# Attention stage: unsplit value projection on TensorE, reordered split-precision products, and more rounds per loop pass

A Trainium2 kernel in raw Bass, reviewed for correctness before it was run.

## The reference

~~~python
import numpy as np
import jax
import jax.numpy as jnp
def _softmax(x, axis=-1):
    return jax.nn.softmax(x, axis=axis)
def _gelu(x):
    return jax.nn.gelu(x, approximate=True)
def _silu(x):
    return jax.nn.silu(x)
def _sigmoid(x):
    return jax.nn.sigmoid(x)
def _layernorm(x, axis=-1, eps=1e-05):
    m = jnp.mean(x, axis=axis, keepdims=True)
    v = jnp.var(x, axis=axis, keepdims=True)
    return (x - m) / jnp.sqrt(v + eps)
def _scatter_add(tgt, idx, src, axis=0):
    return tgt.at[idx].add(src)
def _segment_sum(src, seg, n):
    return jax.ops.segment_sum(src, seg, n)
kernel_name = 'mk_rec_standalone_d1_rec_r8_7784cc'
def setup_inputs(seed: int=0):
    np.random.seed(seed)
    _w = jnp.asarray
    def _rec_inputs():
        import jax
        import jax.numpy as jnp
        _rk = jax.random.key(seed)
        r_dense_input = jax.random.uniform(jax.random.fold_in(_rk, 1), (2048, 13), jnp.float32, 0.0, 0.999986)
        r_sparse_input = jnp.stack([jax.random.randint(jax.random.fold_in(jax.random.fold_in(_rk, 2), 0), (2048,), 0, 1250, jnp.int32), jax.random.randint(jax.random.fold_in(jax.random.fold_in(_rk, 2), 1), (2048,), 0, 9996, jnp.int32), jax.random.randint(jax.random.fold_in(jax.random.fold_in(_rk, 2), 2), (2048,), 0, 1250, jnp.int32), jax.random.randint(jax.random.fold_in(jax.random.fold_in(_rk, 2), 3), (2048,), 0, 1250, jnp.int32), jax.random.randint(jax.random.fold_in(jax.random.fold_in(_rk, 2), 4), (2048,), 0, 1250, jnp.int32), jax.random.randint(jax.random.fold_in(jax.random.fold_in(_rk, 2), 5), (2048,), 0, 1250, jnp.int32), jax.random.randint(jax.random.fold_in(jax.random.fold_in(_rk, 2), 6), (2048,), 0, 9999, jnp.int32), jax.random.randint(jax.random.fold_in(jax.random.fold_in(_rk, 2), 7), (2048,), 0, 1250, jnp.int32), jax.random.randint(jax.random.fold_in(jax.random.fold_in(_rk, 2), 8), (2048,), 0, 1250, jnp.int32), jax.random.randint(jax.random.fold_in(jax.random.fold_in(_rk, 2), 9), (2048,), 1, 1250, jnp.int32), jax.random.randint(jax.random.fold_in(jax.random.fold_in(_rk, 2), 10), (2048,), 1, 9998, jnp.int32), jax.random.randint(jax.random.fold_in(jax.random.fold_in(_rk, 2), 11), (2048,), 2, 1250, jnp.int32), jax.random.randint(jax.random.fold_in(jax.random.fold_in(_rk, 2), 12), (2048,), 0, 9999, jnp.int32), jax.random.randint(jax.random.fold_in(jax.random.fold_in(_rk, 2), 13), (2048,), 1, 9998, jnp.int32), jax.random.randint(jax.random.fold_in(jax.random.fold_in(_rk, 2), 14), (2048,), 0, 1250, jnp.int32), jax.random.randint(jax.random.fold_in(jax.random.fold_in(_rk, 2), 15), (2048,), 0, 1250, jnp.int32), jax.random.randint(jax.random.fold_in(jax.random.fold_in(_rk, 2), 16), (2048,), 2, 9999, jnp.int32), jax.random.randint(jax.random.fold_in(jax.random.fold_in(_rk, 2), 17), (2048,), 1, 1250, jnp.int32), jax.random.randint(jax.random.fold_in(jax.random.fold_in(_rk, 2), 18), (2048,), 1, 1250, jnp.int32), jax.random.randint(jax.random.fold_in(jax.random.fold_in(_rk, 2), 19), (2048,), 1, 1250, jnp.int32), jax.random.randint(jax.random.fold_in(jax.random.fold_in(_rk, 2), 20), (2048,), 0, 1250, jnp.int32), jax.random.randint(jax.random.fold_in(jax.random.fold_in(_rk, 2), 21), (2048,), 1, 1250, jnp.int32), jax.random.randint(jax.random.fold_in(jax.random.fold_in(_rk, 2), 22), (2048,), 0, 1250, jnp.int32), jax.random.randint(jax.random.fold_in(jax.random.fold_in(_rk, 2), 23), (2048,), 1, 1250, jnp.int32), jax.random.randint(jax.random.fold_in(jax.random.fold_in(_rk, 2), 24), (2048,), 2, 1250, jnp.int32), jax.random.randint(jax.random.fold_in(jax.random.fold_in(_rk, 2), 25), (2048,), 2, 1250, jnp.int32)], axis=1)
        return (r_dense_input, r_sparse_input)
    r_dense_input, r_sparse_input = _rec_inputs()
    def _L0_rec_setup():
        import jax, jax.numpy as jnp
        import numpy as np
        B = 1024
        N_DENSE = 13
        N_SPARSE = 26
        FEAT_NUM = 1250
        E = 64
        H = 8
        ATT_LAYERS = 3
        IN_DIM = (N_DENSE + N_SPARSE) * E
        HIDDEN = [IN_DIM, 1024, 512, 256]
        def _dnn(x, ws, bs):
            for w, b in zip(ws, bs):
                x = jax.nn.relu(x @ w.T + b)
            return x
        def _interact(x, wq, wv, wr):
            b, f, e = x.shape
            d = e // H
            q = jnp.einsum('bfe,oe->bfo', x, wq).reshape(b, f, H, d)
            v = jnp.einsum('bfe,oe->bfo', x, wv).reshape(b, f, H, d)
            scores = jnp.einsum('bihd,bjhd->bhij', q, q) / d ** 0.5
            attn = jax.nn.softmax(scores, axis=-1)
            out = jnp.einsum('bhij,bjhd->bihd', attn, v).reshape(b, f, e)
            return jax.nn.relu(out + jnp.einsum('bfe,oe->bfo', x, wr))
        key = jax.random.key(seed)
        ks = iter(jax.random.split(key, 40))
        s = 0.02
        inp = {'dense_input': jax.random.uniform(next(ks), (B, N_DENSE), dtype=jnp.float32), 'sparse_input': jax.random.randint(next(ks), (B, N_SPARSE), 0, FEAT_NUM, dtype=jnp.int32).astype(jnp.int64), 'dense_embed': jax.random.normal(next(ks), (N_DENSE, E), dtype=jnp.float32) * s, 'sparse_embed': jax.random.normal(next(ks), (N_SPARSE, FEAT_NUM, E), dtype=jnp.float32) * s, 'lin_w': jax.random.normal(next(ks), (1, IN_DIM), dtype=jnp.float32) * s, 'lin_b': jnp.zeros((1,), dtype=jnp.float32)}
        for pre in ('dnn', 'att_dnn'):
            for i in range(3):
                inp[f'{pre}_w{i}'] = jax.random.normal(next(ks), (HIDDEN[i + 1], HIDDEN[i]), dtype=jnp.float32) * s
                inp[f'{pre}_b{i}'] = jnp.zeros((HIDDEN[i + 1],), dtype=jnp.float32)
            inp[f'{pre}_out_w'] = jax.random.normal(next(ks), (1, HIDDEN[-1]), dtype=jnp.float32) * s
            inp[f'{pre}_out_b'] = jnp.zeros((1,), dtype=jnp.float32)
        inp['att_wq'] = jax.random.normal(next(ks), (ATT_LAYERS, E, E), dtype=jnp.float32) * s
        inp['att_wv'] = jax.random.normal(next(ks), (ATT_LAYERS, E, E), dtype=jnp.float32) * s
        inp['att_wr'] = jax.random.normal(next(ks), (ATT_LAYERS, E, E), dtype=jnp.float32) * s
        return inp
    _L0_rec_all = _L0_rec_setup()
    _L0_rec_in = {k: v for k, v in _L0_rec_all.items() if k in ('dense_embed', 'sparse_embed', 'lin_w', 'lin_b', 'dnn_w0', 'dnn_b0', 'dnn_w1', 'dnn_b1', 'dnn_w2', 'dnn_b2', 'dnn_out_w', 'dnn_out_b', 'att_dnn_w0', 'att_dnn_b0', 'att_dnn_w1', 'att_dnn_b1', 'att_dnn_w2', 'att_dnn_b2', 'att_dnn_out_w', 'att_dnn_out_b', 'att_wq', 'att_wv', 'att_wr')}
    del _L0_rec_all
    return {'r_dense_input': r_dense_input, 'r_sparse_input': r_sparse_input, 'L0_rec_dense_embed': _L0_rec_in['dense_embed'], 'L0_rec_sparse_embed': _L0_rec_in['sparse_embed'], 'L0_rec_lin_w': _L0_rec_in['lin_w'], 'L0_rec_lin_b': _L0_rec_in['lin_b'], 'L0_rec_dnn_w0': _L0_rec_in['dnn_w0'], 'L0_rec_dnn_b0': _L0_rec_in['dnn_b0'], 'L0_rec_dnn_w1': _L0_rec_in['dnn_w1'], 'L0_rec_dnn_b1': _L0_rec_in['dnn_b1'], 'L0_rec_dnn_w2': _L0_rec_in['dnn_w2'], 'L0_rec_dnn_b2': _L0_rec_in['dnn_b2'], 'L0_rec_dnn_out_w': _L0_rec_in['dnn_out_w'], 'L0_rec_dnn_out_b': _L0_rec_in['dnn_out_b'], 'L0_rec_att_dnn_w0': _L0_rec_in['att_dnn_w0'], 'L0_rec_att_dnn_b0': _L0_rec_in['att_dnn_b0'], 'L0_rec_att_dnn_w1': _L0_rec_in['att_dnn_w1'], 'L0_rec_att_dnn_b1': _L0_rec_in['att_dnn_b1'], 'L0_rec_att_dnn_w2': _L0_rec_in['att_dnn_w2'], 'L0_rec_att_dnn_b2': _L0_rec_in['att_dnn_b2'], 'L0_rec_att_dnn_out_w': _L0_rec_in['att_dnn_out_w'], 'L0_rec_att_dnn_out_b': _L0_rec_in['att_dnn_out_b'], 'L0_rec_att_wq': _L0_rec_in['att_wq'], 'L0_rec_att_wv': _L0_rec_in['att_wv'], 'L0_rec_att_wr': _L0_rec_in['att_wr']}
def reference(r_dense_input, r_sparse_input, L0_rec_dense_embed, L0_rec_sparse_embed, L0_rec_lin_w, L0_rec_lin_b, L0_rec_dnn_w0, L0_rec_dnn_b0, L0_rec_dnn_w1, L0_rec_dnn_b1, L0_rec_dnn_w2, L0_rec_dnn_b2, L0_rec_dnn_out_w, L0_rec_dnn_out_b, L0_rec_att_dnn_w0, L0_rec_att_dnn_b0, L0_rec_att_dnn_w1, L0_rec_att_dnn_b1, L0_rec_att_dnn_w2, L0_rec_att_dnn_b2, L0_rec_att_dnn_out_w, L0_rec_att_dnn_out_b, L0_rec_att_wq, L0_rec_att_wv, L0_rec_att_wr):
    import jax
    import jax.numpy as jnp
    def _L0_rec_ref(dense_input, sparse_input, dense_embed, sparse_embed, lin_w, lin_b, dnn_w0, dnn_b0, dnn_w1, dnn_b1, dnn_w2, dnn_b2, dnn_out_w, dnn_out_b, att_dnn_w0, att_dnn_b0, att_dnn_w1, att_dnn_b1, att_dnn_w2, att_dnn_b2, att_dnn_out_w, att_dnn_out_b, att_wq, att_wv, att_wr):
        import jax, jax.numpy as jnp
        import numpy as np
        B = 1024
        N_DENSE = 13
        N_SPARSE = 26
        FEAT_NUM = 1250
        E = 64
        H = 8
        ATT_LAYERS = 3
        IN_DIM = (N_DENSE + N_SPARSE) * E
        HIDDEN = [IN_DIM, 1024, 512, 256]
        def _dnn(x, ws, bs):
            for w, b in zip(ws, bs):
                x = jax.nn.relu(x @ w.T + b)
            return x
        def _interact(x, wq, wv, wr):
            b, f, e = x.shape
            d = e // H
            q = jnp.einsum('bfe,oe->bfo', x, wq).reshape(b, f, H, d)
            v = jnp.einsum('bfe,oe->bfo', x, wv).reshape(b, f, H, d)
            scores = jnp.einsum('bihd,bjhd->bhij', q, q) / d ** 0.5
            attn = jax.nn.softmax(scores, axis=-1)
            out = jnp.einsum('bhij,bjhd->bihd', attn, v).reshape(b, f, e)
            return jax.nn.relu(out + jnp.einsum('bfe,oe->bfo', x, wr))
        b = dense_input.shape[0]
        dense_part = dense_input[:, :, None] * dense_embed[None]
        sparse_part = sparse_embed[jnp.arange(N_SPARSE)[None, :], sparse_input]
        all_input = jnp.concatenate([dense_part, sparse_part], axis=1).reshape(b, -1)
        linear_out = all_input @ lin_w.T + lin_b
        dnn_out = _dnn(all_input, (dnn_w0, dnn_w1, dnn_w2), (dnn_b0, dnn_b1, dnn_b2))
        dnn_out = dnn_out @ dnn_out_w.T + dnn_out_b
        att = all_input.reshape(b, -1, E)
        for i in range(ATT_LAYERS):
            att = _interact(att, att_wq[i], att_wv[i], att_wr[i])
        att_flat = att.reshape(b, -1)
        att_out = _dnn(att_flat, (att_dnn_w0, att_dnn_w1, att_dnn_w2), (att_dnn_b0, att_dnn_b1, att_dnn_b2))
        att_out = att_out @ att_dnn_out_w.T + att_dnn_out_b
        return jax.nn.sigmoid(linear_out + dnn_out + att_out).squeeze()
    y = _L0_rec_ref(r_dense_input, r_sparse_input, L0_rec_dense_embed, L0_rec_sparse_embed, L0_rec_lin_w, L0_rec_lin_b, L0_rec_dnn_w0, L0_rec_dnn_b0, L0_rec_dnn_w1, L0_rec_dnn_b1, L0_rec_dnn_w2, L0_rec_dnn_b2, L0_rec_dnn_out_w, L0_rec_dnn_out_b, L0_rec_att_dnn_w0, L0_rec_att_dnn_b0, L0_rec_att_dnn_w1, L0_rec_att_dnn_b1, L0_rec_att_dnn_w2, L0_rec_att_dnn_b2, L0_rec_att_dnn_out_w, L0_rec_att_dnn_out_b, L0_rec_att_wq, L0_rec_att_wv, L0_rec_att_wr)
    return y
_drawn_inputs = setup_inputs
def setup_inputs(seed=0):
    import zlib
    import numpy as np
    out = dict(_drawn_inputs(seed))
    spreads = {'L0_rec_dnn_b0': (0.0, 0.8),
     'L0_rec_dnn_b1': (0.0, 0.8),
     'L0_rec_dnn_b2': (0.0, 0.513),
     'L0_rec_att_dnn_b0': (0.0, 0.8),
     'L0_rec_att_dnn_b1': (0.0, 0.8),
     'L0_rec_att_dnn_b2': (0.0, 0.8)}
    factors = {'r_dense_input': 8.0,
     'L0_rec_dense_embed': 8.0,
     'L0_rec_sparse_embed': 7.446,
     'L0_rec_lin_w': 7.617,
     'L0_rec_dnn_w0': 8.0,
     'L0_rec_dnn_w1': 8.0,
     'L0_rec_dnn_w2': 8.0,
     'L0_rec_dnn_out_w': 2.699,
     'L0_rec_att_dnn_w0': 8.0,
     'L0_rec_att_dnn_w1': 64.0,
     'L0_rec_att_dnn_w2': 8.0,
     'L0_rec_att_dnn_out_w': 8.0,
     'L0_rec_att_wq': 8.0,
     'L0_rec_att_wv': 8.0,
     'L0_rec_att_wr': 8.0}
    for name, (base, spread) in spreads.items():
        noise = np.random.default_rng([zlib.crc32(name.encode()), seed]).standard_normal(out[name].shape)
        drawn = base * np.exp(spread * noise) if base else spread * noise
        out[name] = jnp.asarray(drawn.astype(out[name].dtype))
    for name, factor in factors.items():
        out[name] = (out[name] * factor).astype(out[name].dtype)
    return out
~~~

## The kernel before

This version passed the check below.

Parts that the change does not touch are left out, as marked.

~~~python
from contextlib import ExitStack
import numpy as np
import concourse.bass as bass
from concourse import mybir
F32 = mybir.dt.float32
F32R = mybir.dt.float32r
I32 = mybir.dt.int32
ALU = mybir.AluOpType
ACT = mybir.ActivationFunctionType
AX_X = mybir.AxisListType.X
P = 128
E = 64
H = 8
D = 8
HALVES = 2
QUADS = 4
LAYERS = 3
PACK = 3
LANES = 4
GROUPS = 8
CHUNK = GROUPS * PACK
STREAMS = 3
STEP = STREAMS * CHUNK
ROUNDS = 2
BEHIND = 2 * CHUNK
BATCH = 256
def constants(F):
    T = PACK * F
    p = np.arange(P)
    lane = (p // D) % LANES
    c = {}
    c["ident"] = np.eye(P)
    c["same_sample"] = (lane[:, None] == lane[None, :]) & (lane[:, None] < PACK)
    c["is_sample"] = lane[:, None] == np.arange(PACK)[None, :]
    c["minus_diag"] = -1.0 * ((p % F)[:, None] == np.arange(F)[None, :])
    ones = (p // F)[:, None] == (p // F)[None, :]
    c["ones_block"] = ones
    sample = p // F
    v = np.zeros((P, D))
    for s in range(PACK):
        v[:, s] = sample == s
    v[:, PACK] = sample == 0
    c["sum_columns"] = v
    return {k: np.ascontiguousarray(a, dtype=np.float32) for k, a in c.items()}
def build_kernel(nc, a, out):
    B = a["dense"].shape[0]
    ND, NS = a["dense"].shape[1], a["sparse"].shape[1]
    F = ND + NS
    K0 = F * E
    TILES = B // P
    STEPS = -(-B // STEP)
    x_dram = nc.dram_tensor("x_rows", ((STEPS + 1) * STEP, K0), F32, kind="Internal").ap()
    att_dram = nc.dram_tensor("att_rows", (STEPS * STEP + BEHIND, K0), F32, kind="Internal").ap()
    with ExitStack() as whole:
        sb = lambda name, shape, dt=F32: whole.enter_context(nc.sbuf_tensor(name, shape, dt))
        sem = lambda name: whole.enter_context(nc.semaphore(name))
        lin_sum = sb("lin_sum", [P, TILES])
        dnn_sum = sb("dnn_sum", [P, TILES])
        att_sum = sb("att_sum", [P, TILES])
        ident = sb("ident", [P, P])
        def clear(sems):
            with nc.Block() as block:
# ... lines 63 to 71 left out
                def _(dve):
                    for s in sems[2::4]:
                        dve.sem_clear(s)
                @block.tensor
                def _(pe):
                    for s in sems[3::4]:
# ... lines 78 to 82 left out
def dnn_stage(nc, sem, a, pre, rows_dram, first_row, total, ident, clear, lin_sum):
    gathers = lin_sum is not None
    B, ND = a["dense"].shape
    NS = a["sparse"].shape[1]
    ROWS = a["table"].shape[0] // NS
    K0, H1 = a[pre + "_w0"].shape
    H2, H3 = a[pre + "_w1"].shape[1], a[pre + "_w2"].shape[1]
    TILES = B // P
    KC = -(-K0 // P)
    KL = K0 - (KC - 1) * P
    KH = KC // 2
    HI, LO = 0, 1
    PRODUCTS = ((HI, HI), (LO, HI), (HI, LO))
    Q = BATCH // P
    BATCHES = B // BATCH
    TILES1, TILES2, TILES3 = H1 // P, H2 // P, H3 // P
    with ExitStack() as ctx:
        sb = lambda name, shape, dt=F32: ctx.enter_context(nc.sbuf_tensor(f"{pre}_{name}", shape, dt))
        psum = lambda name, shape: ctx.enter_context(nc.psum_tensor(f"{pre}_{name}", shape, F32))
# ... lines 102 to 104 left out
        w3 = sb("w3_sb", [P, TILES3])
        biases = [sb(f"b{n}_sb", [P, w // P]) for n, w in enumerate((H1, H2, H3))]
        x = sb("x", [P, Q, K0])
        xT = sb("xT", [P, 2, KC, BATCH], F32R)
# ... lines 109 to 131 left out
        if gathers:
# ... lines 133 to 155 left out
            GATHER = 16 * NS
# ... lines 157 to 172 left out
        BIASES = REST = 48
# ... lines 174 to 203 left out
        LIN_STEPS = 2 * KC
# ... lines 205 to 216 left out
        def turn_rows(pe, n, pair):
            if pair >= 3:
                pe.wait_ge(copied, pair - 2)
            for c in (2 * pair, 2 * pair + 1):
                k = P if c < KC - 1 else KL
                for q in range(Q):
# ... lines 223 to 227 left out
                    last = nc.tensor.transpose(psT[0:k, pair % 3, c % 2, q * P:(q + 1) * P],
                                               x[:, q, c * P:c * P + k], ident[:])
            last.then_inc(turned, 1)
        def parts_of(pair):
            if pair < KH - 1:
                return ((P, slice(2 * pair, 2 * pair + 2), slice(0, 2)),)
            return tuple((k, slice(2 * pair + c, 2 * pair + c + 1), slice(c, c + 1)) for c, k in enumerate((P, KL)))
        def high_rows(act, pair):
            act.wait_ge(turned, pair + 1)
            for k, to, c in parts_of(pair):
                last = nc.scalar.activation(xT[0:k, HI, to, :], psT[0:k, pair % 3, c, :], ACT.Copy)
            last.then_inc(x_hi, 1)
        def low_rows(dve, pair):
            dve.wait_ge(x_hi, pair + 1)
            for k, to, c in parts_of(pair):
                last = nc.vector.tensor_tensor(xT[0:k, LO, to, :], psT[0:k, pair % 3, c, :],
                                               xT[0:k, HI, to, :].bitcast(F32), ALU.subtract)
            last.then_inc(copied, 1)
        def pad_weights():
            nc.gpsimd.memset(w0[KL:P, KC - 1, :], 0.0).then_inc(pad_set, 1)
        PIECES = 2 * TILES1
# ... lines 249 to 251 left out
        def high_piece(act, i):
            act.wait_ge(w0_in[i % PIECES // 2], 32)
            nc.scalar.activation(w_part[:, i % 2, HI], raw_piece(i), ACT.Copy).then_inc(w_hi, 1)
        def low_piece(i):
            nc.vector.tensor_tensor(w_part[:, i % 2, LO], raw_piece(i), w_part[:, i % 2, HI].bitcast(F32),
                                    ALU.subtract).then_inc(w_ready, 1)
        def body(n, last_turn):
# ... lines 259 to 263 left out
            with nc.Block() as block:
# ... lines 265 to 276 left out
                def _(pe):
                    for i in range(PIECES):
# ... lines 279 to 283 left out
                        for c in range(j * KH, (j + 1) * KH):
                            k = KL if c == KC - 1 else P
                            for m, (wp, xp) in enumerate(PRODUCTS):
                                last = nc.tensor.matmul(ps[:, t % 4, :], w_part[0:k, i % 2, wp, c - j * KH, :],
                                                        xT[0:k, xp, c, :], start=(c == 0 and m == 0),
                                                        stop=(c == KC - 1 and m == 2))
                        last.then_inc(product if j else half_done, 1)
                    tile = TILES1
                    for layer, w, kc, tiles in ((1, w1, TILES1, TILES2), (2, w2, TILES2, TILES3)):
                        src = h[layer - 1]
                        for t in range(tiles):
# ... lines 295 to 302 left out
                            for c in range(kc):
                                last = nc.tensor.matmul(ps[:, tile % 4, :], w[:, c, t * P:(t + 1) * P],
                                                        src[:, c, :], start=(c == 0), stop=(c == kc - 1))
                            last.then_inc(product, 1)
                            tile += 1
                    if gathers:
                        linear_sum(pe)
                    pe.wait_ge(relued, tile)
                    for q in range(Q):
                        for c in range(TILES3):
                            last = nc.tensor.matmul(psY[:, 0, q:q + 1], h[2][:, c, q * P:(q + 1) * P], w3[:, c:c + 1],
                                                    start=(c == 0), stop=(c == TILES3 - 1))
                    last.then_inc(y_done, 1)
                @block.scalar
                def _(act):
                    def relu(layer, tile, t):
                        act.wait_ge(product, tile + 1)
                        nc.scalar.activation(h[layer][:, t, :], ps[:, tile % 4, :], ACT.Relu,
                                             bias=biases[layer][:, t:t + 1]).then_inc(relued, 1)
                    act.wait_ge(biases_in, BIASES)
                    for i in range(2, PIECES + ahead):
# ... lines 324 to 361 left out
        if gathers:
            with nc.Block() as block:
                @block.sync
                def _(sp):
# ... lines 366 to 372 left out
                    for row in pieces:
                        count = min(P, rows_dram.shape[0] - row)
                        sp.dma_start(rows_dram[row:row + count, :], x[0:count, 0, :]).then_inc(zeros_stored, 16)
                    sp.wait_ge(zeros_stored, 16 * len(pieces))
                @block.scalar
                def _(act):
# ... lines 379 to 399 left out
            with nc.Block() as block:
# ... lines 401 to 404 left out
                def _(sp):
                    load_embed(sp)
                    store_rows(sp, 0)
                @block.tensor
                def _(pe):
                    for pair in range(KH):
# ... lines 411 to 425 left out
        else:
            with nc.Block() as block:
# ... lines 428 to 431 left out
                def _(act):
# ... lines 433 to 435 left out
                        high_piece(act, i)
                    for pair in range(KH):
                        high_rows(act, pair)
                @block.tensor
                def _(pe):
                    for pair in range(KH):
                        turn_rows(pe, 0, pair)
                @block.gpsimd
                def _(pool):
                    pad_weights()
                @block.vector
                def _(dve):
                    for i in range(2):
                        dve.wait_ge(w_hi, i + 1)
                        low_piece(i)
                    for pair in range(KH):
                        low_rows(dve, pair)
        clear(sems)
        if BATCHES > 1:
            with nc.Fori(0, BATCHES - 1) as n:
                body(n, False)
        body(BATCHES - 1, True)
def attention_stage(nc, sem, a, x_dram, att_dram, ident, clear, F, K0, STEPS):
    T = PACK * F
    HF = GROUPS * F
    HC = QUADS * F
    SCALE = float(D) ** -0.5
    PAIR = 2
    PT = PAIR * F
    TT = GROUPS // PAIR
    SPLIT = 3
    HS = HF // SPLIT
    PIECES = HALVES * SPLIT
    UNITS = LAYERS * STREAMS
    WT = LAYERS * HALVES * HALVES
    HI, LO = 0, 1
    PRODUCTS = ((HI, HI), (LO, HI), (HI, LO))
    with ExitStack() as ctx:
        sb = lambda name, shape, dt=F32: ctx.enter_context(nc.sbuf_tensor(name, shape, dt))
        psum = lambda name, shape: ctx.enter_context(nc.psum_tensor(name, shape, F32))
        wq, wv, wr = (sb(n, [P, 2, LAYERS, HALVES, HALVES, P], F32R) for n in ("wq", "wv", "wr"))
        is_sample = sb("is_sample", [P, PACK])
        minus_diag = sb("minus_diag", [P, F])
        ones_block = sb("ones_block", [P, P], F32R)
        v_sb = sb("v_sb", [T, GROUPS, H, 32])
        o_sb = sb("o_sb", [P, HALVES, HF])
        xt = [sb(f"xt{s}", [PT, TT, PACK, E]) for s in range(STREAMS)]
        xL = [sb(f"xL{s}", [P, 2, HALVES, HF], F32R) for s in range(STREAMS)]
        q_bd = [sb(f"q_bd{s}", [P, HALVES, GROUPS, T]) for s in range(STREAMS)]
        q_heads = [sb(f"q_heads{s}", [P, HALVES, GROUPS, QUADS, F]) for s in range(STREAMS)]
        x_perm = sb("x_perm", [PT, TT, HALVES, P])
        recips_wide = sb("recips_wide", [HS, PIECES, P])
        psP = psum("psP", [P, HALVES, 512])
        psO = psum("psO", [P, HALVES, 512])
        psS = psum("psS", [P, 3, 512])
        psV = psum("psV", [P, 512])
        consts_in = sem("consts_in")
        consts_step = sem("consts_step")
        consts_ready = sem("consts_ready")
        with ExitStack() as early:
            raw = {n: early.enter_context(nc.sbuf_tensor(n + "_raw", [P, WT, P], F32)) for n in ("wq", "wv", "wr")}
            ones_raw = early.enter_context(nc.sbuf_tensor("ones_raw", [P, P], F32))
            same_sample = early.enter_context(nc.sbuf_tensor("same_sample", [P, P], F32))
            sum_columns = early.enter_context(nc.sbuf_tensor("sum_columns", [P, D], F32))
            with nc.Block() as block:
                @block.sync
                def _(sp):
                    for dst, name in ((same_sample, "same_sample"), (ones_raw, "ones_block"),
                                      (sum_columns, "sum_columns"), (is_sample, "is_sample"),
                                      (minus_diag, "minus_diag")):
                        sp.dma_start(dst[:], a[name]).then_inc(consts_in, 16)
                    for n in ("wq", "wv", "wr"):
                        sp.dma_start(raw[n][:].rearrange("p t n -> p (t n)"), a["att_" + n]).then_inc(consts_in, 16)
                @block.gpsimd
                def _(pool):
                    nc.gpsimd.memset(x_perm[:], 0.0).then_inc(consts_ready, 1)
                    nc.gpsimd.memset(xL[STREAMS - 1][:].bitcast(F32), 0.0).then_inc(consts_ready, 1)
                    for s in range(STREAMS):
                        nc.gpsimd.memset(q_heads[s][:], 0.0).then_inc(consts_ready, 1)
                @block.vector
                def _(dve):
                    nc.vector.memset(o_sb[:], 1.0).then_inc(consts_ready, 1)
                    nc.vector.memset(psO[:], 1.0).then_inc(consts_ready, 1)
                    dve.wait_ge(consts_in, 128)
                    for k, (n, w) in enumerate((("wq", wq), ("wv", wv), ("wr", wr))):
                        w_hi, w_lo = (w[:, part].rearrange("p l i o n -> p (l i o) n") for part in (HI, LO))
                        nc.vector.tensor_tensor(raw[n][:], raw[n][:], same_sample[:].unsqueeze(1).to_broadcast(
                            [P, WT, P]), ALU.mult).then_inc(consts_step, 1)
# ... lines 524 to 537 left out
        recips = sb("recips", [HS, PIECES, QUADS * LANES])
        mixed = sb("mixed", [P, HALVES, HF])
        q_sb = sb("q_sb", [P, HALVES, HF])
        v_lanes = sb("v_lanes", [P, HALVES, HF])
        v_bd = [sb(f"v_bd{s}", [P, HALVES, GROUPS, T]) for s in range(STREAMS)]
        x_out = sb("x_out", [P, GROUPS, HALVES, F])
        xt_in = [sem(f"xt_in{s}") for s in range(STREAMS)]
        permuted = sem("permuted")
# ... lines 546 to 548 left out
        taken_lo = sem("taken_lo")
        hi_ready = sem("hi_ready")
        lo_ready = sem("lo_ready")
        q_done = sem("q_done")
        q_copied = sem("q_copied")
        q_spread = sem("q_spread")
        vals_done = sem("vals_done")
        vals_copied = sem("vals_copied")
        vals_spread = sem("vals_spread")
# ... lines 558 to 565 left out
        exp_done = sem("exp_done")
        mix_done = sem("mix_done")
        o_copied = sem("o_copied")
        sums_turned = sem("sums_turned")
        recip_done = sem("recip_done")
        recip_back = sem("recip_back")
        normed = sem("normed")
        res_done = sem("res_done")
        res_added = sem("res_added")
        stored = sem("stored")
        x_out_set = sem("x_out_set")
        sems = xt_in + [taken_hi, taken_lo, permuted, widened, turned, hi_ready, lo_ready,
                        q_done, q_copied, q_spread, vals_done, vals_copied, vals_spread, v_done,
                        v_copied, s_done, max_done, hi_done, rest_done, diag_ready, shifted,
                        exp_done, mix_done, o_copied, sums_turned, recip_done, recip_back,
                        normed, res_done, res_added]
        def load_xt(eng, s, row):
            for t in range(TT):
                for g in range(PAIR):
                    src = x_dram[bass.ds(row + PACK * (t * PAIR + g), PACK), :].rearrange("s (f e) -> f s e", e=E)
                    eng.dma_start(xt[s][g * F:(g + 1) * F, t, :, :], src).then_inc(xt_in[s], 16)
        XT = 16 * TT * PAIR
        def store_out(sp, row):
            for q in range(QUADS):
                for k in range(PACK):
                    dst = att_dram[bass.ds(row, CHUNK), :].rearrange("(g s) n -> s g n", s=PACK)[k].rearrange(
                        "g (q d c) -> q d g c", q=QUADS, d=D)[q]
                    sp.dma_start(dst, x_out[32 * q + D * k:32 * q + D * (k + 1), :, :, :].rearrange(
                        "p g h f -> p g (h f)")).then_inc(stored, 16)
        STORE = 16 * QUADS * PACK
        def pe_turn(pe):
            for hf in range(HALVES):
                for t in range(TT):
                    last = nc.tensor.transpose(psP[:, hf, t * PT:(t + 1) * PT], x_perm[:, t, hf, :],
                                               ident[0:PT, 0:PT])
            last.then_inc(turned, 1)
        def pe_project(pe, s, w, layer, done, halves=range(HALVES), parts=(HI, LO)):
            for ho in halves:
                for n, (wp, xp, hi) in enumerate((wp, xp, hi) for wp, xp in PRODUCTS for hi in range(HALVES)):
                    if xp in parts:
                        last = nc.tensor.matmul(psP[:, ho, 0:HF], w[:, wp, layer, hi, ho, :], xL[s][:, xp, hi, :],
                                                start=(n == 0), stop=(n == len(PRODUCTS) * HALVES - 1))
            if ho == HALVES - 1 and LO in parts:
                last.then_inc(done, 1)
        def pe_values(pe, s, pair):
            for j in range(PAIR):
                for hf in range(HALVES):
                    last = nc.tensor.transpose(psV[0:T, (j * HALVES + hf) * P:(j * HALVES + hf + 1) * P],
                                               v_bd[s][:, hf, pair * PAIR + j, :], ident[:])
            last.then_inc(v_done, 1)
        def pe_turn_sums(pe):
            for hf in range(HALVES):
                for c in range(SPLIT):
                    last = nc.tensor.transpose(psP[0:HS, hf, c * P:(c + 1) * P],
                                               o_sb[:, hf, c * HS:(c + 1) * HS], ident[:])
            last.then_inc(sums_turned, 1)
        def pe_turn_back(pe):
            for hf in range(HALVES):
                for c in range(SPLIT):
                    last = nc.tensor.transpose(psP[:, hf, c * HS:(c + 1) * HS], recips_wide[:, hf * SPLIT + c, :],
                                               ident[0:HS, 0:HS])
            last.then_inc(recip_back, 1)
        def dve_recip(dve):
            for hf in range(HALVES):
                src = psP[0:HS, hf, 0:SPLIT * P].rearrange("p (c r) -> p c r", r=32)[:, :, PACK * D:PACK * D + LANES]
                last = nc.vector.reciprocal(recips[:, hf * SPLIT:(hf + 1) * SPLIT, :].rearrange(
                    "p c (q r) -> p (c q) r", q=QUADS), src)
            last.then_inc(recip_done, 1)
        def act_widen(act):
            nc.scalar.activation(recips_wide.rearrange("p c (r d) -> p c r d", d=D),
                                 recips[:].unsqueeze(3).to_broadcast([HS, PIECES, QUADS * LANES, D]), ACT.Copy) \
              .then_inc(widened, 1)
        def dve_norm(dve):
            nc.vector.tensor_tensor(mixed[:], o_sb[:], psP[:, :, 0:HF], ALU.mult).then_inc(normed, 1)
        def dve_add(dve):
            nc.vector.tensor_tensor(mixed[:], mixed[:], psP[:, :, 0:HF], ALU.add).then_inc(res_added, 1)
        def dve_copy_mixed(dve):
            nc.vector.tensor_copy(o_sb[:], psO[:, :, 0:HF]).then_inc(o_copied, 1)
        def act_relu(act, s, is_out):
            if is_out:
                nc.scalar.activation(x_out[:].rearrange("p g h f -> p h g f"),
                                     mixed[:].rearrange("p h (g f) -> p h g f", f=F), ACT.Relu) \
                  .then_inc(hi_ready, 1)
            else:
                nc.scalar.activation(xL[s][:, HI], mixed[:], ACT.Relu).then_inc(hi_ready, 1)
        def dve_low(dve, s):
            nc.vector.scalar_tensor_tensor(out=xL[s][:, LO], in0=mixed[:], scalar=0.0,
                                           in1=xL[s][:, HI].bitcast(F32), op0=ALU.max, op1=ALU.subtract) \
              .then_inc(lo_ready, 1)
        def act_take(act, s):
            nc.scalar.activation(xL[s][:, HI], psP[:, :, 0:HF], ACT.Copy).then_inc(taken_hi, 1)
        def dve_take_low(dve, s):
            nc.vector.tensor_tensor(xL[s][:, LO], psP[:, :, 0:HF], xL[s][:, HI].bitcast(F32), ALU.subtract) \
              .then_inc(taken_lo, 1)
        def permute(pool, s, t):
# ... lines 661 to 663 left out
        def act_copy_q(act):
            nc.scalar.activation(q_sb[:], psP[:, :, 0:HF], ACT.Copy).then_inc(q_copied, 1)
        def by_group(t):
            return t[:].rearrange("p h (g f) -> p (h g) f", f=F)
# ... lines 668 to 677 left out
        def act_copy_v(act):
            nc.scalar.activation(v_lanes[:], psP[:, :, 0:HF], ACT.Copy).then_inc(vals_copied, 1)
        def value_block(engine, s, k):
            dst = v_bd[s][:].rearrange("p h g t -> p (h g) t")[:, :, k * F:(k + 1) * F]
# ... lines 682 to 690 left out
        with nc.Block() as block:
# ... lines 692 to 697 left out
            def _(pool):
# ... lines 699 to 703 left out
                for t in range(TT):
                    permute(pool, 1, t)
            @block.tensor
            def _(pe):
                pe.wait_ge(permuted, TT)
# ... lines 709 to 714 left out
            def _(act):
# ... lines 716 to 721 left out
                q_head(nc.scalar, 0, 1).then_inc(q_spread, 1)
                act.wait_ge(vals_done, 1)
                act_copy_v(act)
                act.wait_ge(vals_copied, 1)
# ... lines 726 to 738 left out
        TURN_X, VALUES, TURN_SUMS, QUERY, TURN_BACK, RESIDUAL = 0, 2, 3, 4, 5, 6
        PAIR_AT = (0, 1, 3, 5)
        PERMUTE = 3
        SHIFT, MIX = 2, 3
        stream = lambda u: u % STREAMS
        layer = lambda u: u // STREAMS % LAYERS
        def pass_chunks(row, stored_before, rounds):
            units = rounds * UNITS
            slots = GROUPS * units
            is_out = [layer(u - 1) == LAYERS - 1 for u in range(units)]
            turns_x = [layer(u + 1) == 0 for u in range(units)]
            assert all(is_out[u - 1] == turns_x[u] for u in range(units))
            outs = lambda u: sum(is_out[:u + 1])
            turned_at = lambda u: sum(turns_x[:u + 1])
            with nc.Block() as block:
                @block.sync
                def _(sp):
# ... lines 756 to 759 left out
                    for u in range(units):
                        if not is_out[u]:
                            continue
                        s, rnd = stream(u + 2), (u + 2) // UNITS
                        if u + UNITS < units or s == STREAMS - 1:
                            sp.wait_ge(permuted, TT * outs(u))
                            load_xt(sp, s, row + (rnd + 1) * STEP + s * CHUNK)
                        if u < units - 1:
                            sp.wait_ge(hi_ready, u + 1)
                            store_out(sp, row + store * CHUNK)
                            store += 1
                    sp.wait_ge(xt_in[STREAMS - 1], XT * rounds)
                @block.tensor
                def _(pe):
                    for n in range(slots + MIX):
                        u, g = n // GROUPS, n % GROUPS
                        s = stream(u)
                        if n < slots:
                            if g == 0 and u:
                                pe.wait_ge(q_spread, 2 * u)
                            if n >= 3:
                                pe.wait_ge(exp_done, n - 2)
                            for hf in range(HALVES):
                                last = nc.tensor.matmul(psS[0:T, n % 3, hf * HC:(hf + 1) * HC],
                                                        q_bd[s][:, hf, g, :], q_heads[s][:, hf, g, :, :],
                                                        start=(hf == 0), stop=False, skip_group_check=True)
                            last.then_inc(s_done, 1)
                        if SHIFT <= n < slots + SHIFT:
                            k = n - SHIFT
                            pe.wait_ge(diag_ready, 2 * (k + 1))
                            for part in (HI, LO):
                                last = nc.tensor.matmul(psS[0:T, k % 3, 0:H * F], ones_block[0:T, 0:T],
                                                        m_diag[:, k % 3, part].rearrange("p h f -> p (h f)"),
                                                        start=False, stop=(part == LO), skip_group_check=True)
                            last.then_inc(shifted, 1)
                        if n >= MIX:
                            mu, mg = (n - MIX) // GROUPS, (n - MIX) % GROUPS
                            if mg == 0 and mu:
                                pe.wait_ge(o_copied, mu)
                            if mg % PAIR == 0:
                                pe.wait_ge(v_copied, TT * mu + mg // PAIR + 1)
                            pe.wait_ge(exp_done, n - MIX + 1)
                            for h in range(H):
                                hf, q = h // QUADS, h % QUADS
                                last = nc.tensor.matmul(
                                    psO[32 * q:32 * q + PACK * (D + 1), hf, mg * F:(mg + 1) * F],
                                    v_sb[:, mg, h, 0:PACK * (D + 1)], e_sb[:, (n - MIX) % 3, h, :],
                                    start=True, stop=True)
                            last.then_inc(mix_done, 1)
                        if n < slots:
                            if g == TURN_X and turns_x[u]:
                                if u:
                                    pe.wait_ge(permuted, TT * turned_at(u - 1))
                                    pe.wait_ge(res_added, u)
                                pe_turn(pe)
                            if g == VALUES:
                                if turns_x[u]:
                                    pe.wait_ge(taken_lo, turned_at(u))
                                    pe_project(pe, stream(u + 1), wv, layer(u + 1), vals_done)
                                else:
                                    pe.wait_ge(lo_ready, u + 1 - turned_at(u))
                                    pe_project(pe, stream(u + 1), wv, layer(u + 1), vals_done, parts=(LO,))
                            if g == VALUES - 1 and not turns_x[u]:
                                pe.wait_ge(hi_ready, u)
                                pe_project(pe, stream(u + 1), wv, layer(u + 1), vals_done, parts=(HI,))
                            if g == TURN_SUMS:
                                if u:
                                    pe.wait_ge(o_copied, u)
                                pe.wait_ge(vals_copied, u + 1)
                                pe_turn_sums(pe)
                            if g == QUERY:
                                pe.wait_ge(recip_done, u + 1)
                                pe_project(pe, stream(u + 1), wq, layer(u + 1), q_done)
                            if g == TURN_BACK:
                                pe.wait_ge(q_copied, u + 1)
                                pe.wait_ge(widened, u + 1)
                                pe_turn_back(pe)
                            if g == RESIDUAL:
                                pe.wait_ge(normed, u + 1)
                            if g >= RESIDUAL:
                                pe_project(pe, stream(u - 1), wr, layer(u - 1), res_done, (g - RESIDUAL,))
                            if g in PAIR_AT:
                                pair = PAIR_AT.index(g)
                                if pair == 0 and u:
                                    pe.wait_ge(vals_spread, PACK * u)
                                if TT * u + pair:
                                    pe.wait_ge(v_copied, TT * u + pair)
                                pe_values(pe, s, pair)
                @block.vector
                def _(dve):
                    for n in range(slots):
                        u, g = n // GROUPS, n % GROUPS
                        dve.wait_ge(s_done, n + 1)
                        if n >= 4:
                            dve.wait_ge(diag_ready, 2 * (n - 3))
                        nc.vector.tensor_reduce(
                            m[:, n % 4, :], psS[0:T, n % 3, 0:H * F].rearrange("p (h f) -> p h f", h=H),
                            AX_X, ALU.max).then_inc(max_done, 1)
                        if g == VALUES + 2:
                            dve.wait_ge(vals_copied, u + 1)
                            value_block(nc.vector, stream(u + 1), 2).then_inc(vals_spread, 1)
                        if g == QUERY + 1:
                            dve.wait_ge(q_copied, u + 1)
                            q_block(dve, stream(u + 1), 0)
                        if g == QUERY + 2:
                            q_block(dve, stream(u + 1), 1)
                            q_block(dve, stream(u + 1), 2)
                        if g == QUERY + 3:
                            q_head(nc.vector, stream(u + 1), 2).then_inc(q_spread, 1)
                        if g == MIX - 1 and u:
                            dve.wait_ge(mix_done, GROUPS * u)
                            dve.wait_ge(normed, u)
# ... lines 872 to 875 left out
                        nc.vector.tensor_tensor(m_lo[:, n % 4, :], m[:, n % 4, :], m_hi[:, n % 4, :].bitcast(F32),
                                                ALU.subtract).then_inc(rest_done, 1)
                        if g == TURN_X and turns_x[u]:
                            dve.wait_ge(taken_hi, turned_at(u))
                            dve_take_low(dve, stream(u + 1))
                        if g == 0 and u and not is_out[u - 1]:
                            dve.wait_ge(hi_ready, u)
                            dve_low(dve, stream(u - 2))
                        if g == TURN_SUMS:
                            dve.wait_ge(sums_turned, u + 1)
# ... lines 886 to 888 left out
                        if g == TURN_BACK:
                            dve.wait_ge(recip_back, u + 1)
                            if u:
                                dve.wait_ge(hi_ready, u)
                            dve_norm(dve)
                        if g == RESIDUAL + 1:
# ... lines 895 to 901 left out
                def _(pool):
                    for n in range(slots):
                        u, g = n // GROUPS, n % GROUPS
                        pool.wait_ge(max_done, n + 1)
                        if n >= 3:
                            pool.wait_ge(shifted, n - 2)
                        for part, src in ((HI, m), (LO, m_lo)):
                            if part == LO:
                                pool.wait_ge(rest_done, n + 1)
                            nc.gpsimd.tensor_tensor(m_diag[:, n % 3, part],
                                                    src[:, n % 4, :].unsqueeze(2).to_broadcast([T, H, F]),
                                                    minus_diag[0:T, :].unsqueeze(1).to_broadcast([T, H, F]),
                                                    ALU.mult).then_inc(diag_ready, 1)
                        if is_out[u] and PERMUTE <= g < PERMUTE + TT:
                            if g == PERMUTE:
                                if u + 2 >= UNITS:
                                    pool.wait_ge(xt_in[stream(u + 2)], XT * ((u + 2) // UNITS))
                                pool.wait_ge(turned, turned_at(u))
                            permute(pool, stream(u + 2), g - PERMUTE)
                @block.scalar
                def _(act):
                    for n in range(slots + SHIFT):
# ... lines 924 to 949 left out
                        if g == VALUES:
                            act.wait_ge(vals_done, u + 1)
                            if u:
                                act.wait_ge(vals_spread, PACK * u)
# ... lines 954 to 975 left out
        OUTS = STREAMS * STORE
# ... lines 977 to 981 left out
        with nc.Block() as block:
# ... lines 983 to 1006 left out
            def _(sp):
                store_out(sp, STEPS * STEP)
                sp.wait_ge(hi_ready, 1)
                store_out(sp, STEPS * STEP + CHUNK)
                sp.wait_ge(stored, STEPS * OUTS + 2 * STORE)
def finish_stage(nc, a, out, lin_sum, dnn_sum, att_sum, ident, TILES):
    with ExitStack() as ctx:
        sb = lambda name, shape: ctx.enter_context(nc.sbuf_tensor(name, shape, F32))
        sem = lambda name: ctx.enter_context(nc.semaphore(name))
# ... lines 1016 to 1019 left out
        ps = ctx.enter_context(nc.psum_tensor("ps_y", [TILES, P], F32))
# ... lines 1021 to 1025 left out
        with nc.Block() as block:
# ... lines 1027 to 1043 left out
            def _(pe):
                pe.wait_ge(step, 4)
                nc.tensor.transpose(ps[:], y[:], ident[:]).then_inc(y_turned, 1)
            @block.scalar
            def _(act):
                act.wait_ge(y_turned, 1)
                nc.scalar.activation(yT[:], ps[:], ACT.Sigmoid).then_inc(y_ready, 1)
def lay_out(inputs):
    g = {k.replace("L0_rec_", ""): np.asarray(v) for k, v in inputs.items()}
    c = np.ascontiguousarray
    NS, ROWS, _ = g["sparse_embed"].shape
    ND = g["dense_embed"].shape[0]
    F = ND + NS
# ... lines 1057 to 1079 left out
def kernel(**inputs):
# ... lines 1081 to 1084 left out
    aps = {k: nc.dram_tensor(f"in_{k}", v.shape, mybir.dt.from_np(v.dtype), kind="ExternalInput").ap()
           for k, v in arrays.items()}
    B = arrays["dense"].shape[0]
    out = nc.dram_tensor("out_y", (B,), F32, kind="ExternalOutput").ap()
# ... lines 1089 to 1092 left out
~~~

## The change

The value projection for the next stream used to run in two pieces: the products with the high part of x one slot early, and those with the low part once it was ready. The change issues each projection as one accumulation group of six matmuls per half, in the slot `g == VALUES`, after the low part is ready. The three split-precision products are reordered so that the high weights are used with both parts of x before the low weights. Each pass of the attention loop now unrolls four rounds instead of two, so the barriers and semaphore clears between passes are paid half as often.

~~~diff
--- before.py
+++ after.py
@@ -20,9 +20,9 @@
 GROUPS = 8
 CHUNK = GROUPS * PACK
 STREAMS = 3
 STEP = STREAMS * CHUNK
-ROUNDS = 2
+ROUNDS = 4
 BEHIND = 2 * CHUNK
 BATCH = 256
 def constants(F):
     T = PACK * F
@@ -468,9 +468,9 @@
     PIECES = HALVES * SPLIT
     UNITS = LAYERS * STREAMS
     WT = LAYERS * HALVES * HALVES
     HI, LO = 0, 1
-    PRODUCTS = ((HI, HI), (LO, HI), (HI, LO))
+    PRODUCTS = ((HI, HI), (HI, LO), (LO, HI))
     with ExitStack() as ctx:
         sb = lambda name, shape, dt=F32: ctx.enter_context(nc.sbuf_tensor(name, shape, dt))
         psum = lambda name, shape: ctx.enter_context(nc.psum_tensor(name, shape, F32))
         wq, wv, wr = (sb(n, [P, 2, LAYERS, HALVES, HALVES, P], F32R) for n in ("wq", "wv", "wr"))
@@ -598,15 +598,15 @@
                 for t in range(TT):
                     last = nc.tensor.transpose(psP[:, hf, t * PT:(t + 1) * PT], x_perm[:, t, hf, :],
                                                ident[0:PT, 0:PT])
             last.then_inc(turned, 1)
-        def pe_project(pe, s, w, layer, done, halves=range(HALVES), parts=(HI, LO)):
+        def pe_project(pe, s, w, layer, done, halves=range(HALVES)):
             for ho in halves:
-                for n, (wp, xp, hi) in enumerate((wp, xp, hi) for wp, xp in PRODUCTS for hi in range(HALVES)):
-                    if xp in parts:
-                        last = nc.tensor.matmul(psP[:, ho, 0:HF], w[:, wp, layer, hi, ho, :], xL[s][:, xp, hi, :],
-                                                start=(n == 0), stop=(n == len(PRODUCTS) * HALVES - 1))
-            if ho == HALVES - 1 and LO in parts:
+                steps = [(hi, wp, xp) for wp, xp in PRODUCTS for hi in range(HALVES)]
+                for n, (hi, wp, xp) in enumerate(steps):
+                    last = nc.tensor.matmul(psP[:, ho, 0:HF], w[:, wp, layer, hi, ho, :], xL[s][:, xp, hi, :],
+                                            start=(n == 0), stop=(n == len(steps) - 1))
+            if ho == HALVES - 1:
                 last.then_inc(done, 1)
         def pe_values(pe, s, pair):
             for j in range(PAIR):
                 for hf in range(HALVES):
@@ -814,15 +814,11 @@
                                 pe_turn(pe)
                             if g == VALUES:
                                 if turns_x[u]:
                                     pe.wait_ge(taken_lo, turned_at(u))
-                                    pe_project(pe, stream(u + 1), wv, layer(u + 1), vals_done)
                                 else:
                                     pe.wait_ge(lo_ready, u + 1 - turned_at(u))
-                                    pe_project(pe, stream(u + 1), wv, layer(u + 1), vals_done, parts=(LO,))
-                            if g == VALUES - 1 and not turns_x[u]:
-                                pe.wait_ge(hi_ready, u)
-                                pe_project(pe, stream(u + 1), wv, layer(u + 1), vals_done, parts=(HI,))
+                                pe_project(pe, stream(u + 1), wv, layer(u + 1), vals_done)
                             if g == TURN_SUMS:
                                 if u:
                                     pe.wait_ge(o_copied, u)
                                 pe.wait_ge(vals_copied, u + 1)
~~~

## The check

The check is the build for the chip, then a run in the instruction-level simulator with its race detector on. The run must end, and the outputs must be finite and agree with the reference within bounds. The ways it can end:

A. it passes
B. a data race: two accesses to the same memory (SBUF, PSUM or DRAM) that nothing orders, a PSUM bank conflict among them
C. a semaphore race: a wait that different increments can meet, or an increment or clear that is not ordered with a wait and can change what the wait sees
D. deadlock or hang: instructions wait on each other for ever, whether the build finds the cycle, the simulator stops, or the run times out
E. NaN or inf turns up in an output or on the way
F. wrong values: finite, but they differ from the reference by more than the check allows
G. a read of memory that was never written or still holds another tile's data, or an access out of bounds
H. the build refuses the kernel: no space, an operand or instruction that the hardware rules do not allow, or a check of the builder such as low-precision accumulation
I. the chip stops the program with an error

## The review, before the run

**Removed wait on `hi_ready`.** This is the main risk. For units with `not turns_x[u]`, TensorE used to wait `hi_ready >= u` at `g == VALUES - 1`; now it waits only `pe.wait_ge(lo_ready, u + 1 - turned_at(u))`.
- VectorE issues `dve_low` once for each `u >= 1` with `not is_out[u - 1]`. The assert ties `is_out[u - 1]` to `turns_x[u]`, and unit 0 turns x. The increments through unit u therefore number exactly `u + 1 - turned_at(u)`.
- Before that `dve_low`, VectorE runs `dve.wait_ge(hi_ready, u)`. The order is ScalarE relu, `hi_ready`, VectorE low part, `lo_ready`, TensorE. TensorE's reads of `xL[s][:, HI]` and `xL[s][:, LO]` are both covered.
- The `turns_x` branch already used the same transitive chain: TensorE waits only `taken_lo` and reads HI, which was written under `taken_hi`.

**`psP` reuse.** In a non-turning unit, the previous unit's `dve_add` is the last reader before the value projection.
- In a non-turning unit, `hi_ready` follows the relu of `mixed`, which needs that add. `lo_ready` therefore orders the read before the first `start=True`.
- In a turning unit, `pe_turn` waits `res_added` (except in unit 0, which opens the block), and the projection waits `taken_lo`, after both readers of the turned x.
- Later users are unchanged: TURN_SUMS waits `vals_copied`, QUERY waits `recip_done`, TURN_BACK waits `q_copied`, and RESIDUAL waits `normed`.

**Other work that leaned on the old wait.** Between its old place in g=1 and VALUES in g=2, TensorE touches `psV`, `psS` and `psO`. These are guarded by `v_copied`, `vals_spread`, `exp_done`, `diag_ready` and `o_copied`. `mixed` is protected by VectorE's own `hi_ready` wait before `dve_norm`. The store of `x_out` has SyncE's own wait.

**Accumulation flags.** There are six steps per half, with `start` at n=0 and `stop` at n=5. Each half of `psP` is 512 fp32, one 2 KiB bank, so each group's start clears only its own bank, consistent with the Trainium skill's PSUM page. HI×HI, HI×LO and LO×HI are all still present; only the fp32 summation order changes. The tuple `(hi, wp, xp)` is unpacked in the order in which it is built.

**Increments of `done`.** `ho == HALVES - 1` gives one increment for the full calls. The residual passes `(0,)` and then `(1,)`, so it gives one per unit. All visible callers fit the new signature; no visible call passes `parts`.

**Deadlock.** The change removes a wait and adds none. Matmuls move to a slot that already waited on `lo_ready`, so no new cycle arises in the visible code.

**ROUNDS = 4.** STEP is 72 and STEPS is ceil(2048/72) = 29. Before, 29 = 14·2 + 1; now 29 = 7·4 + 1. The remainder is still one round.
- Units per full pass are 36 and slots are 288.
- Stream 2 loads at u = 0, 9, 18, 27, four loads, matching the closing wait `XT * rounds` = 512.
- Streams 0 and 1 reload at u = 7, 16, 25 and u = 8, 17, 26. GpSimd's waits need four loads each, up to u = 34 and 35. The remaining load must come from the omitted start of the SyncE block, as it did with two rounds.
- Each reload waits `permuted` at `TT * outs(u)`, so `xt[s]` is not overwritten while it is being permuted.
- Stores inside the visible loop number 3·rounds − 1. The previous pass's last output completes 3·rounds, which agrees with OUTS per step.
- `diag_ready` peaks at 576. `stored` already reaches 17088, so these values are not new territory.

**Sizes.** No SBUF or PSUM tensor depends on ROUNDS. DRAM shapes depend on STEPS only. The loop body doubles in instructions, but the total executed work barely changes.

**Least trusted place.** This is the omitted driver after `OUTS = STREAMS * STORE`, together with ScalarE's omitted waits on `stored`. They must scale `row` and `stored_before` by ROUNDS. The function takes `rounds` as a parameter, and the same remainder path ran before, so a hard-coded 2 is unlikely.

Chances: A 0.88, B 0.04, C 0.01, D 0.02, E 0.005, F 0.02, G 0.01, H 0.01, I 0.005.

Forecast: A

## The result

The version passed the check.

## Which parts matter

Each of these was run through the same check:

- the change without its part at lines 24 to 24 (from `ROUNDS = 2`) of the kernel before: passed the check
- the change without its part at lines 602 to 608 (from `def pe_project(pe, s, w, layer, done, halves=range(HALVES), parts=(HI,`) of the kernel before: passed the check

## Why

**The removed wait on `hi_ready`.** A non-turning unit now reads both parts of `xL` after only `pe.wait_ge(lo_ready, u + 1 - turned_at(u))`. This holds because VectorE, which raises `lo_ready`, first runs `dve.wait_ge(hi_ready, u)` and then `dve_low`. The relu on ScalarE therefore comes before the low part, and the low part before the matmuls. VectorE writes the low part of `stream(u - 2)`, which is `stream(u + 1)` with three streams, and that is the stream TensorE projects.

The counts agree over the longer pass.
- With four rounds there are 36 units. `turns_x` is true at 0, 1, 8, 9, 10, 17, 18, 19, 26, 27, 28 and 35.
- At u = 2, `turned_at` is 2 and the wait is for 1, the first `dve_low`.
- At u = 11, `turned_at` is 5 and the wait is for 7. At u = 34 it is 11 and the wait is for 24, which is every `dve_low` of the pass (36 − 12).

Had `dve_low` not waited on `hi_ready` itself, its own read of the high part would have been left unordered (not run). A wait one lower would have let the matmuls read the previous low part of that stream (not run).

**`psP` between its users.** The first matmul of the joined group overwrites `psP`. In a non-turning unit `dve_add` read it last, and that add precedes the relu, `hi_ready` and `lo_ready`. In a turning unit the readers of the turned x come last: TensorE waits `taken_lo` before the projection, and it waits `res_added` before `pe_turn` except in unit 0, which opens the block. The next writer, `pe_turn_sums`, waits `vals_copied`, so it follows ScalarE's copy of the values.

**Product order and the accumulation flags.** The order (HI, HI), (HI, LO), (LO, HI) suits a group that is issued whole. `start` falls on step 0 and `stop` on step 5, and each half has one 512-column bank to itself.

The old split call took the place of its `stop` from the old order. Its HI call issued steps 0 to 3 and its LO call steps 4 and 5. With the new order and the split kept, the HI call would issue steps 0, 1, 4 and 5, with `stop` on 5. Steps 2 and 3 would follow after the group was marked finished (not run). So the reordering relies on the joining, while the joined group could keep either order (not run). The Trainium skill's PSUM page reports that the last-in-group flag has no observable effect on hardware, so on the chip the misplaced `stop` would not by itself change the sum.

The run without the new `pe_project` passed. The old definition with its default `parts=(HI, LO)` issues the same six matmuls per half, the same flags and the same single increment. That rewrite is tidying once the call site no longer passes `parts`.

**`ROUNDS`.** The run with `ROUNDS = 2` kept also passed, so the joined projection holds at either length. With 29 steps, four rounds leave 7 full passes and one round over, as 14 passes of two left one. Every visible bound uses `units` or `rounds`.
- Stream 2 loads at u = 0, 9, 18 and 27, which matches the closing wait `XT * rounds` of 512.
- Streams 0 and 1 have three visible reloads each, and GpSimd asks for up to four loads. The first must come from the omitted start of the block.
- If the unprinted driver steps `row` by `rounds * STEP`, the furthest row that any pass loads stays within the `(STEPS + 1) * STEP` rows of `x_dram`.

**What is not settled.** No run put back only the product order or only the split call. The driver that steps `row` by rounds is not printed, nor are ScalarE's waits on `stored`. Only the passing check vouches for them.

## On a chip

The pass says nothing of speed: fewer passes mean fewer barriers, but the loop body doubles and the value projection no longer starts early. The Trainium skill's "Advanced Engine Details and Errata" gives an instruction cache of two 256-instruction lines on most engines, so the longer body may cost instruction fetches. How the float32r products round on silicon rests on nothing shown.

## The review in hindsight

The forecast was right. The deciding step was "The order is ScalarE relu, `hi_ready`, VectorE low part, `lo_ready`, TensorE", backed by the count that the increments through unit u "number exactly `u + 1 - turned_at(u)`". Together these closed the one place where a wait was taken away.

The review also counted the loads and stores per pass instead of trusting the parameter, and named the unprinted driver as the least trusted place. The pass shows no fault there.

Its remark that the product order changes only the "fp32 summation order" is right for the joined calls, where `start` and `stop` stay on the first and last step. It did not mention that under the old split calls the new order would have put `stop` ahead of the low-part products. Nothing hung on that, because the same change joins the calls.

## What to carry to other kernels

When a wait is removed, find the producer behind the wait that remains and check that it waited on the removed semaphore itself; then count increments against the waits at the first, a middle and the last trip. When `start` and `stop` come from the position in a list, a reordering of that list must be checked against every call that issues only part of it. When an unroll factor changes, recount the remainder, the loads and the stores per pass with the new number.
